# A change to a kernel

A Trainium2 kernel in Tile for eight cores. Each change is traced through the code before it is run; then its result is given, and at the end why.

## The inputs

From the reference program:

~~~python
kernel_name = 'mk_decoder_postln_d1_seqx_r8_4dee4f'
~~~

The reference program's inputs, by name, type and shape, before any split over the cores:

~~~text
x: bfloat16 [16, 56, 128]
ctx_768: bfloat16 [16, 1500, 96]
L0_attn_in_proj_w: bfloat16 [128, 288]
L0_attn_conv_w: bfloat16 [4, 1, 288]
L0_attn_conv_b: bfloat16 [288]
L0_attn_theta: bfloat16 [1, 1, 32, 4, 4]
L0_attn_decay_slopes: bfloat16 [28]
L0_attn_anchor_slopes: bfloat16 [4]
L0_attn_score_scale: bfloat16 [32]
L0_attn_deriv_logits: bfloat16 [3]
L0_attn_norm_scale: bfloat16 [32]
L0_attn_W_re: bfloat16 [16, 4]
L0_attn_W_im: bfloat16 [16, 4]
L0_attn_out_proj_w: bfloat16 [128, 128]
L0_xattn_Wq: bfloat16 [128, 128]
L0_xattn_bq: bfloat16 [128]
L0_xattn_Wk: bfloat16 [96, 128]
L0_xattn_bk: bfloat16 [128]
L0_xattn_Wv: bfloat16 [96, 128]
L0_xattn_bv: bfloat16 [128]
L0_ffn_Wr: bfloat16 [8, 128]
L0_ffn_br: bfloat16 [8]
L0_ffn_W1: bfloat16 [8, 512, 128]
L0_ffn_b1: bfloat16 [8, 512]
L0_ffn_W2: bfloat16 [8, 128, 512]
L0_ffn_b2: bfloat16 [8, 128]
L0_ffn_gamma: bfloat16 [128]
L0_ffn_beta: bfloat16 [128]
~~~

## The kernel

This version passes the check below.

~~~python
import math
import concourse.bass as bass
import concourse.tile as tile
from concourse import mybir
ACT = mybir.ActivationFunctionType
OP = mybir.AluOpType
AX = mybir.AxisListType
F32 = mybir.dt.float32
F16 = mybir.dt.float16
BF = mybir.dt.bfloat16
E = mybir.EngineType
U32 = mybir.dt.uint32
I32 = mybir.dt.int32
SHARD = ("core_a", "core_b", "hbm")
MAGIC = 12582912.0
TWO_PI = 6.283185
T = 128
def input_shard_spec():
    return {
        "x": (SHARD, None, None),
        "ctx_768": (SHARD, None, None),
        "L0_ffn_W1": (SHARD, None, None),
        "L0_ffn_b1": (SHARD, None),
        "L0_ffn_W2": (SHARD, None, None),
    }
def bcast(ap, parts):
    return ap.unsqueeze(0).broadcast_to([parts] + list(ap.shape))
def kernel(tc: tile.TileContext, ins: dict, outs: list) -> None:
    nc = tc.nc
    V, S, G, PE, SY = nc.vector, nc.scalar, nc.gpsimd, nc.tensor, nc.sync
    ins = {k: v[tuple(slice(None) for _ in v.shape)] for k, v in ins.items()}
    A = {k[8:]: v for k, v in ins.items() if k.startswith("L0_attn_")}
    X = {k[9:]: v for k, v in ins.items() if k.startswith("L0_xattn_")}
    Fn = {k[7:]: v for k, v in ins.items() if k.startswith("L0_ffn_")}
    x_in, ctx_in, out = ins["x"], ins["ctx_768"], outs[0][:, :, :]
    groups = [list(range(8))]
    with (
        tc.tile_pool(name="sb", bufs=1) as sb,
        tc.tile_pool(name="ps", bufs=5, space=bass.MemoryType.PSUM) as psf,
        tc.tile_pool(name="psb", bufs=3, space=bass.MemoryType.PSUM) as psb,
        tc.manual_schedule(engines={E.PE, E.Activation, E.DVE, E.SP}),
    ):
        def st(shape, dt, name):
            return sb.tile(shape, dt, name=name)
        def pt(shape, dt, name):
            return psf.tile(shape, dt, name=name, tag="f")
        def pb(shape, dt, name):
            return psb.tile(shape, dt, name=name, tag="b")
        cw = st([128, 4, 288], BF, "cw")
        SY.dma_start(out=cw[:], in_=bcast(A["conv_w"].rearrange("j o c -> j (o c)"), 128))
        w_in = st([128, 288], BF, "w_in")
        S.dma_start(out=w_in[:], in_=A["in_proj_w"])
        S.preload_act_table_set("natural_log_exp_and_others")
        x_bf = st([56, 2, 128], BF, "x_bf")
        SY.dma_start(out=x_bf[:], in_=x_in.rearrange("b l d -> l b d"))
        ssc = st([T, 32], BF, "ssc")
        SY.dma_start(out=ssc[:], in_=bcast(A["score_scale"], T))
        cb = st([1, 288], BF, "cb")
        SY.dma_start(out=cb[:], in_=A["conv_b"].unsqueeze(0))
        th = st([T, 512], BF, "th")
        SY.dma_start(out=th[:], in_=bcast(A["theta"].flatten(), T))
        dl = st([T, 3], BF, "dl")
        SY.dma_start(out=dl[:], in_=bcast(A["deriv_logits"], T))
        w1 = st([128, 4, 128], BF, "w1")
        ctr = st([125, 2, 12, 96], BF, "ctr")
        SY.dma_start(out=ctr[:].rearrange("p b c d -> p b (c d)"), in_=ctx_in.rearrange("b (p c) d -> p b (c d)", c=12))
        SY.dma_start(out=w1[:], in_=Fn["W1"].rearrange("e (p c) d -> p (e c) d", c=4))
        b1 = st([128, 4], BF, "b1")
        SY.dma_start(out=b1[:], in_=Fn["b1"].rearrange("e (p c) -> p (e c)", c=4))
        wq = st([128, 128], BF, "wq")
        SY.dma_start(out=wq[:], in_=X["Wq"])
        wk = st([96, 128], BF, "wk")
        SY.dma_start(out=wk[:], in_=X["Wk"])
        wo = st([128, 128], BF, "wo")
        SY.dma_start(out=wo[:], in_=A["out_proj_w"])
        w2 = st([128, 512], BF, "w2")
        SY.dma_start(out=w2[:], in_=Fn["W2"].rearrange("e d f -> d (e f)"))
        bq = st([128, 1], BF, "bq")
        SY.dma_start(out=bq[:], in_=X["bq"].unsqueeze(1))
        wv = st([96, 128], BF, "wv")
        SY.dma_start(out=wv[:], in_=X["Wv"])
        bvb = st([T, 128], BF, "bvb")
        SY.dma_start(out=bvb[:], in_=bcast(X["bv"], T))
        wr = st([8, 128], BF, "wr")
        SY.dma_start(out=wr[:], in_=Fn["Wr"])
        br = st([T, 8], BF, "br")
        SY.dma_start(out=br[:], in_=bcast(Fn["br"], T))
        b2 = st([8, 128], BF, "b2")
        SY.dma_start(out=b2[:], in_=Fn["b2"])
        gam = st([T, 128], BF, "gam")
        SY.dma_start(out=gam[:], in_=bcast(Fn["gamma"], T))
        bet = st([T, 128], BF, "bet")
        SY.dma_start(out=bet[:], in_=bcast(Fn["beta"], T))
        idb = st([128, 128], BF, "idb")
        V.memset(idb[:], 1.0)
        G.affine_select(out=idb[:], in_=idb[:], pattern=[[1, 128]], compare_op=OP.is_equal,
                        fill=0.0, base=0, channel_multiplier=-1)
        par = st([T, 1], I32, "par")
        G.iota(par[:], pattern=[[0, 1]], base=0, channel_multiplier=1)
        sl = st([T, 32], BF, "sl")
        G.dma_start(out=sl[:, 0:28], in_=bcast(A["decay_slopes"], T))
        G.dma_start(out=sl[:, 28:32], in_=bcast(A["anchor_slopes"], T))
        wri = st([4, 2, 16], BF, "wri")
        nsb = st([4, 2, 4], BF, "nsb")
        x2b = st([T, 128], BF, "x2b")
        V.memset(x2b[:, 127:128], 1.0)
        xT = st([128, 131], BF, "xT")
        V.memset(xT[:], 0.0)
        ones = st([1, 128], BF, "ones")
        V.memset(ones[:], 1.0)
        epst = st([128, 1], F32, "epst")
        V.memset(epst[:], 1e-5)
        hpi = st([T, 1], F32, "hpi")
        V.memset(hpi[:], math.pi / 2)
        lnb = st([128, 1], F32, "lnb")
        V.memset(lnb[:], -10.0 * math.log(2.0))
        tri = st([T, T], BF, "tri")
        V.memset(tri[:], 1.0)
        blk = st([128, 32, 4], BF, "blk")
        V.memset(blk[:], 1.0)
        pos0 = st([T, 1], I32, "pos0")
        V.tensor_scalar(pos0[:], par[:], 63, None, OP.bitwise_and)
        npos = st([T, 32], F32, "npos")
        V.tensor_scalar(npos[:, 0:28], pos0[:].broadcast_to([T, 28]), 55.0, -55.0, OP.min, OP.add)
        V.tensor_scalar(npos[:, 28:32], pos0[:].broadcast_to([T, 4]), 55.0, -1.0, OP.min, OP.mult)
        G.affine_select(out=tri[:], in_=tri[:], pattern=[[1, T]], compare_op=OP.is_ge,
                        fill=0.0, base=0, channel_multiplier=-1)
        G.memset(tri[0:64, 64:128], 0.0)
        wjg = st([128, 4, 128], BF, "wjg")
        G.tensor_tensor(wjg[:], w_in[:, 128:256].unsqueeze(1).broadcast_to([128, 4, 128]), cw[:, :, 128:256], OP.mult)
        for r, k in enumerate(("W_re", "W_im")):
            G.dma_start(out=wri[:, r], in_=A[k].rearrange("(h m) o -> h (m o)", h=4))
        G.dma_start(out=nsb[:], in_=A["norm_scale"].rearrange("(r h m) -> h r m", r=2, h=4))
        pwx = st([T, 32, 4], BF, "pwx")
        pw = st([T, 32], F32, "pw")
        w1m = st([128, 4, 128], BF, "w1m")
        p_xT = pt([128, 2, 64], BF, "p_xT")
        for b in range(2):
            PE.transpose(p_xT[:, b, 0:56], x_bf[:, b], idb[0:56, 0:56])
        wjx = st([128, 4, 128], BF, "wjx")
        wjs = st([128, 4, 32], BF, "wjs")
        V.tensor_tensor(wjs[:], w_in[:, 256:288].unsqueeze(1).broadcast_to([128, 4, 32]), cw[:, :, 256:288], OP.mult)
        V.tensor_tensor(wjx[:], w_in[:, 0:128].unsqueeze(1).broadcast_to([128, 4, 128]), cw[:, :, 0:128], OP.mult)
        V.tensor_copy(xT[:, 3:131].rearrange("d (b l) -> d b l", b=2)[:, :, 0:56], p_xT[:, :, 0:56])
        p_sr = pb([T, 32], F32, "p_sr")
        p_x = pt([T, 128], F32, "p_x")
        p_g = pt([128, T], F32, "p_g")
        for j in range(4):
            PE.matmul(p_sr[:], xT[:, j:j + T], wjs[:, j], start=j == 0, stop=False)
        PE.matmul(p_sr[:], ones[:], cb[:, 256:288], start=False, stop=True)
        for j in range(4):
            PE.matmul(p_x[:], xT[:, j:j + T], wjx[:, j], start=j == 0, stop=False)
        PE.matmul(p_x[:], ones[:], cb[:, 0:128], start=False, stop=True)
        xv = p_x[:]
        na = st([T, 32], F32, "na")
        V.scalar_tensor_tensor(na[:], sl[:], -1.0, sl[:], OP.mult, OP.min)
        spe = st([T, 32], F32, "spe")
        S.activation(spe[:], na[:], ACT.Exp)
        spl = st([T, 32], F32, "spl")
        S.activation(spl[:], spe[:], ACT.Ln, bias=1.0)
        dmx = st([T, 1], F32, "dmx")
        V.tensor_reduce(dmx[:], dl[:], AX.X, OP.max, negate=True)
        s1 = st([T, 32], F32, "s1")
        V.tensor_tensor(s1[:], p_sr[:], ssc[:], OP.mult)
        sp = st([T, 32], F32, "sp")
        V.scalar_tensor_tensor(sp[:], sl[:], 0.0, spl[:], OP.max, OP.add)
        s2 = st([T, 32], F32, "s2")
        V.tensor_scalar(s2[:], s1[:], 20.0, -20.0, OP.min, OP.max)
        dec = st([T, 32], F32, "dec")
        V.tensor_tensor(dec[:], sp[:], npos[:], OP.mult)
        arg = st([T, 32], F32, "arg")
        V.tensor_tensor(arg[:], dec[:], s2[:], OP.add)
        de = st([T, 3], F32, "de")
        dsum = st([T, 1], F32, "dsum")
        S.activation(de[:], dl[:], ACT.Exp, bias=dmx[:], accum_out=dsum[:])
        S.activation(pw[:], arg[:], ACT.Exp)
        S.preload_act_table_set("silu_and_others")
        G.tensor_copy(pwx[:], pw[:].unsqueeze(2).broadcast_to([T, 32, 4]))
        ph = st([T, 4, 128], F32, "ph")
        rr = st([T, 4, 128], F32, "rr")
        uu = st([T, 4, 128], F16, "uu")
        ua = st([T, 4, 128], F16, "ua")
        sc = st([T, 2, 2, 2, 128], BF, "sc")
        rem = st([T, 2, 4, 128], BF, "rem")
        thv = th[:].rearrange("t (k m) -> t m k", m=4)
        for h in range(2):
            hs = slice(2 * h, 2 * h + 2)
            V.scalar_tensor_tensor(ph[:, hs], xv.unsqueeze(1).broadcast_to([T, 2, 128]), 1.0 / (2 * math.pi), thv[:, hs], OP.mult, OP.mult)
        for h in range(2):
            hs = slice(2 * h, 2 * h + 2)
            V.tensor_scalar(rr[:, hs], ph[:, hs], MAGIC, MAGIC, OP.add, OP.subtract)
        V.tensor_tensor(uu[:, 0:2], ph[:, 0:2], rr[:, 0:2], OP.subtract)
        V.tensor_scalar(ua[:, 0:2].bitcast(mybir.dt.int16), uu[:, 0:2].bitcast(mybir.dt.int16), 0x7FFF, None, OP.bitwise_and)
        V.tensor_tensor(uu[:, 2:4], ph[:, 2:4], rr[:, 2:4], OP.subtract)
        V.tensor_scalar(ua[:, 2:4].bitcast(mybir.dt.int16), uu[:, 2:4].bitcast(mybir.dt.int16), 0x7FFF, None, OP.bitwise_and)
        for h in range(2):
            hs = slice(2 * h, 2 * h + 2)
            S.activation(sc[:, h, 1], uu[:, hs], ACT.Sin, scale=TWO_PI)
            S.activation(sc[:, h, 0], ua[:, hs], ACT.Sin, scale=-TWO_PI, bias=hpi[:])
        pl = st([T, 128], F32, "pl")
        V.tensor_scalar(pl[:], xv, de[:, 2:3], de[:, 1:2], OP.mult, OP.subtract)
        pl2 = st([T, 128], F32, "pl2")
        V.tensor_tensor(pl2[:], pl[:], xv, OP.mult)
        pp = st([T, 128], BF, "pp")
        V.scalar_tensor_tensor(pp[:].rearrange("t (k h) -> t k h", h=4), pl2[:].rearrange("t (k h) -> t k h", h=4),
                               de[:, 0:1], pw[:].unsqueeze(2).broadcast_to([T, 32, 4]), OP.subtract, OP.mult)
        p_den = pt([128, T], F32, "p_den")
        PE.matmul(p_den[:], pwx[:].rearrange("t k h -> t (k h)"), tri[:], start=True, stop=True)
        dn = st([128, T], F32, "dn")
        V.tensor_scalar(dn[:], p_den[:], 1e-4, dsum[:], OP.max, OP.mult)
        dn3 = st([128, T], F32, "dn3")
        V.scalar_tensor_tensor(dn3[:], dn[:], 32e-5, dn[:], OP.mult, OP.mult)
        for j in range(4):
            PE.matmul(p_g[:], wjg[:, j], xT[:, j:j + T], start=j == 0, stop=False)
        PE.matmul(p_g[:], cb[:, 128:256], ones[:], start=False, stop=True)
        gt = st([128, T], F32, "gt")
        S.activation(gt[:], p_g[:], ACT.Silu)
        S.preload_act_table_set("natural_log_exp_and_others")
        wns4 = st([4, 8, 4], BF, "wns4")
        G.tensor_tensor(wns4[:], wri[:].rearrange("p r (m o) -> p (r m) o", o=4),
                        nsb[:].rearrange("p r m -> p (r m)").unsqueeze(2).broadcast_to([4, 8, 4]), OP.mult)
        sel = st([4, 32, 4], BF, "sel")
        G.tensor_scalar(sel[:], idb[0:4, 0:4].unsqueeze(1).broadcast_to([4, 32, 4]), -1.0, None, OP.mult)
        G.affine_select(out=blk[:], in_=blk[:], pattern=[[-4, 32], [0, 4]], compare_op=OP.is_ge,
                        fill=0.0, base=0, channel_multiplier=1)
        G.affine_select(out=blk[:], in_=blk[:], pattern=[[4, 32], [0, 4]], compare_op=OP.is_ge,
                        fill=0.0, base=3, channel_multiplier=-1)
        idf = st([128, 128], F32, "idf")
        G.tensor_copy(idf[:], idb[:])
        G.tensor_tensor(w1m[:], w1[:], w1[:, :, 127:128].broadcast_to([128, 4, 128]), OP.subtract)
        G.tensor_copy(w1m[:, :, 127], b1[:])
        cen = st([128, 128], BF, "cen")
        G.tensor_scalar(cen[:], idb[:], -1.0 / 128, None, OP.add)
        bqx = st([128, 128], BF, "bqx")
        G.tensor_copy(bqx[:], bq[:].broadcast_to([128, 128]))
        iot = st([T, 8], F32, "iot")
        G.iota(iot[:], pattern=[[1, 8]], base=0, channel_multiplier=0, allow_small_or_imprecise_dtypes=True)
        p_wn = pb([128, 32], F32, "p_wn")
        PE.matmul(p_wn[:], sel[:].rearrange("p k h -> p (k h)"), wns4[:].rearrange("p r o -> p (r o)"), start=True, stop=True)
        wns = st([128, 8, 4], BF, "wns")
        V.tensor_copy(wns[:].rearrange("p r o -> p (r o)"), p_wn[:])
        bd = st([128, 8, 32, 4], BF, "bd")
        for r in range(2):
            G.tensor_tensor(bd[:, 4 * r:4 * r + 4], blk[:].unsqueeze(1).broadcast_to([128, 4, 32, 4]),
                            wns[:, 4 * r:4 * r + 4].unsqueeze(2).broadcast_to([128, 4, 32, 4]), OP.mult)
        ctxT = st([96, 3, 2, 4, 125], BF, "ctxT")
        def ctx_tr(i):
            p = pb([96, 2, 4, 128], BF, f"p_t{i}")
            for b in range(2):
                for c in range(4):
                    PE.transpose(p[:, b, c, 0:125], ctr[:, b, 4 * i + c], idb[0:125, 0:125])
            return p
        p_t0 = ctx_tr(0)
        for h in range(2):
            V.tensor_tensor(rem[:, h], sc[:, h].rearrange("t r m k -> t (r m) k"), pp[:].unsqueeze(1).broadcast_to([T, 4, 128]), OP.mult)
        num = st([128, 2, 4, T], BF, "num")
        sq = st([128, 2, 4, T], BF, "sq")
        p_n = []
        for h in range(2):
            p = pt([128, 4, T], F32, f"p_n{h}")
            for m in range(4):
                PE.matmul(p[:, m], rem[:, h, m], tri[:], start=True, stop=True)
            p_n.append(p)
        scl = 1.0 / math.sqrt(128.0)
        p_w3 = pb([128, 3, 128], F32, "p_w3")
        PE.matmul(p_w3[:, 0], wq[:], cen[:], start=True, stop=True)
        PE.matmul(p_w3[:, 1], wo[:], idb[:], start=True, stop=True)
        PE.matmul(p_w3[:, 2, 0:96], wk[:], idb[0:96, 0:96], start=True, stop=True)
        w3 = st([128, 3, 128], BF, "w3")
        wqT, woT, wkT = w3[:, 0], w3[:, 1], w3[:, 2, 0:96]
        V.tensor_copy(num[:, 0], p_n[0][:])
        S.copy(w3[:].rearrange("p a b -> p (a b)")[:, 0:352], p_w3[:].rearrange("p a b -> p (a b)")[:, 0:352])
        V.tensor_copy(num[:, 1], p_n[1][:])
        p_a = pb([128, 96], F32, "p_a")
        PE.matmul(p_a[:], wqT, wkT, start=True, stop=True)
        S.activation(sq[:, 0], p_n[0][:], ACT.Square)
        V.tensor_tensor(sq[:, 1], num[:, 1], num[:, 1], OP.mult)
        wa = st([128, 96], BF, "wa")
        S.copy(wa[:], p_a[:])
        cwo = st([128, 2, 96], BF, "cwo")
        p_b = pb([128, 2, 96], F32, "p_b")
        p_y = pt([128, T], F32, "p_y")
        p_ms = pt([128, T], F32, "p_ms")
        blkf = blk[:].rearrange("p k o -> p (k o)")
        order = [(h, r, m) for h in range(2) for r in range(2) for m in range(2)]
        PE.matmul(p_ms[:], idf[:], dn3[:], start=True, stop=False)
        for n, (h, r, m) in enumerate(order[:4]):
            PE.matmul(p_ms[:], blkf, sq[:, h, 2 * r + m], start=False, stop=False)
        PE.matmul(p_b[:, 0], woT, wa[:], start=True, stop=True)
        PE.matmul(p_b[:, 1], bqx[:], wkT, start=True, stop=True)
        for n, (h, r, m) in enumerate(order[4:]):
            PE.matmul(p_ms[:], blkf, sq[:, h, 2 * r + m], start=False, stop=n == 3)
        for n, (h, r, m) in enumerate(order):
            PE.matmul(p_y[:], bd[:, 4 * r + 2 * h + m].rearrange("p k o -> p (k o)"), num[:, h, 2 * r + m], start=n == 0, stop=n == 7)
        V.tensor_copy(cwo[:], p_b[:])
        lv = st([128, T], F32, "lv")
        S.activation(lv[:], p_ms[:], ACT.Ln, scale=2.0 ** -25)
        gr = st([128, T], F32, "gr")
        S.activation(gr[:], lv[:], ACT.Exp, scale=-0.5, bias=lnb[:])
        yg0 = st([128, T], F32, "yg0")
        V.tensor_tensor(yg0[:], p_y[:], gt[:], OP.mult)
        yg = st([128, T], BF, "yg")
        V.tensor_tensor(yg[:], yg0[:], gr[:], OP.mult)
        wrT = st([128, 8], F32, "wrT")
        xTv = xT[:, 3:131]
        p_o = pt([T, 128], F32, "p_o")
        PE.matmul(p_o[:], xTv, idb[:], start=True, stop=False)
        p_q = pt([96, T], F32, "p_q")
        PE.matmul(p_q[:], wa[:], xTv, start=True, stop=False)
        V.tensor_copy(ctxT[:, 0], p_t0[:, :, :, 0:125])
        p_wr = pb([128, 8], BF, "p_wr")
        PE.transpose(p_wr[:], wr[:], idb[0:8, 0:8])
        V.tensor_copy(wrT[:], p_wr[:])
        p_w = pb([128, 8, 128], BF, "p_w")
        for c in range(4):
            PE.transpose(p_w[:, c], w1m[:, c], idb[:])
            PE.transpose(p_w[:, 4 + c], w2[:, c::4], idb[:])
        PE.matmul(p_o[:], yg[:], wo[:], start=False, stop=True)
        PE.matmul(p_q[:], cwo[:, 0], yg[:], start=False, stop=False)
        cnt = [0]
        def stats(src, mid=None):
            i = cnt[0] = cnt[0] + 1
            bs = st([T, 6], F32, f"bs{i}")
            V.bn_stats(bs[:], src)
            mv = st([T, 2], F32, f"mv{i}")
            V.bn_aggr(mv[:], bs[:])
            l = st([T, 1], F32, f"ll{i}")
            S.activation(l[:], mv[:, 1:2], ACT.Ln, bias=epst[:])
            return mv, l
        def rstd(l):
            rs = st([T, 1], F32, f"rs{cnt[0]}")
            S.activation(rs[:], l[:], ACT.Exp, scale=-0.5)
            return rs
        mv1, l1 = stats(p_o[:])
        wsh = st([128, 8, 128], BF, "wsh")
        sd1 = st([T, 1], F32, "sd1")
        S.activation(sd1[:], l1[:], ACT.Exp, scale=0.5)
        rs1 = rstd(l1)
        zc = st([T, 96], BF, "zc")
        V.tensor_scalar(zc[:], cwo[:, 1], sd1[:], None, OP.mult)
        p_t1 = ctx_tr(1)
        PE.matmul(p_q[:], zc[:], idb[:], start=False, stop=True)
        S.copy(wsh[:], p_w[:])
        qk = st([96, T], BF, "qk")
        V.tensor_scalar(qk[:], p_q[:], scl, None, OP.mult)
        wall = st([128, 8, 8, 128], BF, "wall")
        with tc.collective(replica_groups=groups, shared_outs=[wall[:]], sems=1) as cc:
            (recv,) = cc.sems
            inc = cc.remote_dma_broadcast_einops(wall[:].rearrange("p e c f -> p e (c f)"), wsh[:].rearrange("p c f -> p (c f)"),
                                                 remote_sem=recv, repeat="R p f -> S p R f")
            cc.wait_inc(recv, inc, acquire=[wall[:]])
        nm = st([T, 3], F32, "nm")
        nb = st([T, 3], F32, "nb")
        ssum = st([T, 3], F32, "ssum")
        ex = st([T, 12, 125], BF, "ex")
        exT = st([125, 12, T], BF, "exT")
        octT = st([96, 3, T], BF, "octT")
        x1 = st([T, 128], F32, "x1")
        x1v = st([T, 128], F32, "x1v")
        p_O = []
        p_s = []
        def scores(i):
            p = pt([T, 500], F32, f"p_s{i}")
            for b in range(2):
                PE.matmul(p[64 * b:64 * b + 64], qk[:, 64 * b:64 * b + 64], ctxT[:, i, b].rearrange("d c p -> d (c p)"), start=True, stop=True)
            p_s.append(p)
        def smax(i):
            V.tensor_reduce(nm[:, i:i + 1], p_s[i][:], AX.X, OP.max, negate=True)
            if i == 0:
                V.tensor_tensor(nb[:, 0:1], nm[:, 0:1], rs1[:], OP.mult)
            else:
                V.scalar_tensor_tensor(nb[:, i:i + 1], nm[:, i:i + 1], rs1[:], nb[:, i - 1:i], OP.mult, OP.min)
        def sexp(i):
            S.activation(ex[:, 4 * i:4 * i + 4].rearrange("q c p -> q (c p)"), p_s[i][:], ACT.Exp, bias=nb[:, i:i + 1],
                         scale=rs1[:], accum_out=ssum[:, i:i + 1])
        p_e = []
        def extr(i):
            p = pb([125, 4, T], BF, f"p_e{i}")
            for c in range(4):
                PE.transpose(p[:, c], ex[:, 4 * i + c], idb[:])
            p_e.append(p)
        p_oc = []
        def pctx(i):
            p = pt([96, T], F32, f"p_oc{i}")
            for b in range(2):
                for c in range(4):
                    PE.matmul(p[:, 64 * b:64 * b + 64], ctr[:, b, 4 * i + c], exT[:, 4 * i + c, 64 * b:64 * b + 64], start=c == 0, stop=c == 3)
            p_oc.append(p)
        def pv(i):
            p = pt([T, 128], F32, f"p_O{i}")
            PE.matmul(p[:], octT[:, i], wv[:], start=True, stop=True)
            p_O.append(p)
        V.tensor_copy(ctxT[:, 1], p_t1[:, :, :, 0:125])
        scores(0)
        p_t2 = ctx_tr(2)
        scores(1)
        smax(0)
        V.tensor_copy(ctxT[:, 2], p_t2[:, :, :, 0:125])
        sexp(0)
        scores(2)
        smax(1)
        sexp(1)
        smax(2)
        sexp(2)
        V.tensor_scalar(x1[:], p_o[:], mv1[:, 0:1], rs1[:], OP.subtract, OP.mult)
        extr(0)
        V.tensor_copy(exT[:, 0:4], p_e[0][:])
        extr(1)
        V.tensor_tensor(x1v[:], x1[:], bvb[:], OP.add)
        pctx(0)
        V.tensor_copy(exT[:, 4:8], p_e[1][:])
        V.tensor_copy(octT[:, 0], p_oc[0][:])
        extr(2)
        pctx(1)
        V.tensor_copy(exT[:, 8:12], p_e[2][:])
        pv(0)
        ff = st([T, 2], F32, "ff")
        S.activation(ff[:], nb[:, 0:2], ACT.Exp, scale=-1.0, bias=nb[:, 2:3])
        S.copy(octT[:, 1], p_oc[1][:])
        pctx(2)
        pv(1)
        sa = st([T, 3], F32, "sa")
        V.scalar_tensor_tensor(sa[:, 0:1], ssum[:, 0:1], ff[:, 0:1], ssum[:, 2:3], OP.mult, OP.add)
        V.scalar_tensor_tensor(sa[:, 1:2], ssum[:, 1:2], ff[:, 1:2], sa[:, 0:1], OP.mult, OP.add)
        V.reciprocal(sa[:, 2:3], sa[:, 1:2])
        fr = st([T, 2], F32, "fr")
        V.tensor_scalar(fr[:], ff[:], sa[:, 2:3], None, OP.mult)
        S.copy(octT[:, 2], p_oc[2][:])
        a0 = st([T, 128], F32, "a0")
        V.scalar_tensor_tensor(a0[:], p_O[0][:], fr[:, 0:1], x1v[:], OP.mult, OP.add)
        a1 = st([T, 128], F32, "a1")
        V.scalar_tensor_tensor(a1[:], p_O[1][:], fr[:, 1:2], a0[:], OP.mult, OP.add)
        pv(2)
        r2 = st([T, 128], F32, "r2")
        V.scalar_tensor_tensor(r2[:], p_O[2][:], sa[:, 2:3], a1[:], OP.mult, OP.add)
        mv2, l2 = stats(r2[:])
        rs2 = rstd(l2)
        V.tensor_scalar(x2b[:, 0:127], r2[:, 0:127], mv2[:, 0:1], rs2[:], OP.subtract, OP.mult)
        x2 = st([T, 128], F32, "x2")
        V.tensor_scalar(x2[:], r2[:], mv2[:, 0:1], rs2[:], OP.subtract, OP.mult)
        xbt = st([T, 128], F32, "xbt")
        G.tensor_tensor(xbt[:], x2[:], bet[:], OP.add)
        p_x2b = pt([128, T], BF, "p_x2b")
        PE.transpose(p_x2b[:], x2b[:], idb[:])
        x2T = st([128, T], BF, "x2T")
        S.copy(x2T[:], p_x2b[:])
        p_x2 = pt([128, T], F32, "p_x2")
        PE.transpose(p_x2[:], x2[:], idf[:])
        x2Tf = st([128, T], F32, "x2Tf")
        V.tensor_copy(x2Tf[:], p_x2[:])
        hT = st([128, 8, 4, T], BF, "hT")
        p_h = [None] * 8
        def first(e):
            p_h[e] = pt([128, 4, T], F32, f"p_h{e}")
            for c in range(4):
                PE.matmul(p_h[e][:, c], wall[:, e, c], x2T[:], start=True, stop=True)
        def relu(e, eng):
            if eng is S:
                S.activation(hT[:, e], p_h[e][:], ACT.Relu)
            else:
                V.tensor_scalar(hT[:, e], p_h[e][:], 0.0, None, OP.max)
        p_oe = [None] * 8
        def second(e):
            p_oe[e] = pb([T, 128], F32, f"p_oe{e}")
            for c in range(4):
                PE.matmul(p_oe[e][:], hT[:, e, c], wall[:, e, 4 + c], start=c == 0, stop=c == 3)
        first(0)
        p_lg = pt([T, 8], F32, "p_lg")
        PE.matmul(p_lg[:], x2Tf[:], wrT[:], start=True, stop=True)
        first(1)
        first(2)
        lg = st([T, 8], F32, "lg")
        V.tensor_tensor(lg[:], p_lg[:], br[:], OP.add)
        mx = st([T, 8], F32, "mx")
        V.max(mx[:], lg[:])
        nm1 = st([T, 1], F32, "nm1")
        V.tensor_scalar(nm1[:], mx[:, 0:1], -1.0, None, OP.mult)
        ix = st([T, 8], U32, "ix")
        V.max_index(ix[:], mx[:], lg[:])
        relu(0, S)
        ew = st([T, 1], F32, "ew")
        S.activation(ew[:], mx[:, 1:2], ACT.Exp, bias=nm1[:])
        relu(1, V)
        ixf = st([T, 2], F32, "ixf")
        V.tensor_copy(ixf[:], ix[:, 0:2])
        ew1 = st([T, 1], F32, "ew1")
        V.tensor_scalar(ew1[:], ew[:], 1.0, None, OP.add)
        tw1 = st([T, 2], F32, "tw1")
        V.reciprocal(tw1[:, 0:1], ew1[:])
        relu(2, S)
        V.tensor_tensor(tw1[:, 1:2], tw1[:, 0:1], ew[:], OP.mult)
        ra = st([T, 8], F32, "ra")
        rb = st([T, 8], F32, "rb")
        rw = st([T, 8], F32, "rw")
        rwb = st([T, 8], BF, "rwb")
        V.tensor_scalar(ra[:], iot[:], ixf[:, 0:1], tw1[:, 0:1], OP.is_equal, OP.mult)
        V.tensor_scalar(rb[:], iot[:], ixf[:, 1:2], tw1[:, 1:2], OP.is_equal, OP.mult)
        V.tensor_tensor(rw[:], ra[:], rb[:], OP.add)
        V.tensor_tensor(rwb[:], ra[:], rb[:], OP.add)
        second(0)
        first(3)
        second(1)
        first(4)
        p_rT = pt([8, T], BF, "p_rT")
        PE.transpose(p_rT[:], rwb[:], idb[:])
        rT = st([8, T], BF, "rT")
        relu(3, S)
        S.copy(rT[:], p_rT[:])
        acc = x2
        def combine(e, acc):
            nacc = st([T, 128], F32, f"acc{e}")
            V.scalar_tensor_tensor(nacc[:], p_oe[e][:], rw[:, e:e + 1], acc[:], OP.mult, OP.add)
            return nacc
        relu(4, V)
        acc = combine(0, acc)
        second(2)
        first(5)
        acc = combine(1, acc)
        relu(5, S)
        acc = combine(2, acc)
        second(3)
        first(6)
        p_b2 = pt([T, 128], F32, "p_b2")
        PE.matmul(p_b2[:], rT[:], b2[:], start=True, stop=True)
        relu(6, S)
        acc = combine(3, acc)
        second(4)
        first(7)
        acc2 = st([T, 128], F32, "accb")
        V.tensor_tensor(acc2[:], p_b2[:], acc[:], OP.add)
        acc = acc2
        relu(7, S)
        second(5)
        acc = combine(4, acc)
        second(6)
        acc = combine(5, acc)
        second(7)
        acc = combine(6, acc)
        acc = combine(7, acc)
        mv3, l3 = stats(acc[:])
        rs3 = rstd(l3)
        y4 = st([T, 128], F32, "y4")
        V.scalar_tensor_tensor(y4[:], acc[:], mv3[:, 0:1], gam[:], OP.subtract, OP.mult)
        y5 = st([T, 128], F32, "y5")
        V.scalar_tensor_tensor(y5[:], y4[:], rs3[:], xbt[:], OP.mult, OP.add)
        mv4, l4 = stats(y5[:])
        rs4 = rstd(l4)
        mine = st([T, 128], BF, "mine")
        V.tensor_scalar(mine[:], y5[:], mv4[:, 0:1], rs4[:], OP.subtract, OP.mult)
        every = st([T, 8, 128], BF, "every")
        with tc.collective(replica_groups=groups, shared_outs=[every[:]], sems=1) as cc:
            (recv,) = cc.sems
            inc = cc.remote_dma_broadcast_einops(every[:], mine[:], remote_sem=recv, repeat="R p f -> S p R f")
            cc.wait_inc(recv, inc, acquire=[every[:]])
        for b in range(2):
            (SY, S)[b].dma_start(out=out.rearrange("(r b) l d -> b l r d", b=2)[b], in_=every[64 * b:64 * b + 56])
~~~

## The check

Each version is built for the chip and then run in the instruction-level simulator with its race detector on. The run must end, and the outputs must be finite and agree with the reference within bounds. A version can fail by a data race, a semaphore race, a deadlock, NaN or inf, wrong values, a read of memory that it has not written, or a refusal by the build. The simulator fills memory that was never written with NaN and refuses most reads of bytes that still belong to an earlier tile. Tile gives a tile its slot at its first write; tiles of one tag take their slots in the order in which the code first writes them, while other ready work may be reordered; a deadlock over slots is found when the kernel is built. The race detector takes semaphore waits and drains, with what follows from them, as order. Queue order serves between TensorE's matmuls and transposes, except in the row-tile case below; on another engine it does not order a compute instruction's write after an earlier compute instruction's read, whatever the distance. It also counts as data races, when nothing orders them, two engines on one PSUM bank and 32-partition quadrant, reads included; two matmuls from different row tiles of one tiling mode into one bank and quadrant; and two Pool instructions in which different Q7 cores both read or both write the same 16 partitions, the cores being counted from each operand's start partition. A wait on an engine's compute instruction covers its earlier compute instructions. Most reads of SBUF or PSUM bytes last written under another tensor's name are refused, padding included.

## Change 1, to the kernel above

~~~diff
--- before.py
+++ after.py
@@ -53,14 +53,13 @@
         S.preload_act_table_set("natural_log_exp_and_others")
         x_bf = st([56, 2, 128], BF, "x_bf")
         SY.dma_start(out=x_bf[:], in_=x_in.rearrange("b l d -> l b d"))
+        sl = st([T, 32], BF, "sl")
+        SY.dma_start(out=sl[:, 0:28], in_=bcast(A["decay_slopes"], T))
+        SY.dma_start(out=sl[:, 28:32], in_=bcast(A["anchor_slopes"], T))
         ssc = st([T, 32], BF, "ssc")
         SY.dma_start(out=ssc[:], in_=bcast(A["score_scale"], T))
-        cb = st([1, 288], BF, "cb")
-        SY.dma_start(out=cb[:], in_=A["conv_b"].unsqueeze(0))
         th = st([T, 512], BF, "th")
         SY.dma_start(out=th[:], in_=bcast(A["theta"].flatten(), T))
-        dl = st([T, 3], BF, "dl")
-        SY.dma_start(out=dl[:], in_=bcast(A["deriv_logits"], T))
         w1 = st([128, 4, 128], BF, "w1")
         ctr = st([125, 2, 12, 96], BF, "ctr")
         SY.dma_start(out=ctr[:].rearrange("p b c d -> p b (c d)"), in_=ctx_in.rearrange("b (p c) d -> p b (c d)", c=12))
@@ -91,15 +90,18 @@
         SY.dma_start(out=gam[:], in_=bcast(Fn["gamma"], T))
         bet = st([T, 128], BF, "bet")
         SY.dma_start(out=bet[:], in_=bcast(Fn["beta"], T))
+        pool_order = tc.manual_schedule(engines={E.Pool})
+        pool_order.__enter__()
         idb = st([128, 128], BF, "idb")
         V.memset(idb[:], 1.0)
         G.affine_select(out=idb[:], in_=idb[:], pattern=[[1, 128]], compare_op=OP.is_equal,
                         fill=0.0, base=0, channel_multiplier=-1)
         par = st([T, 1], I32, "par")
         G.iota(par[:], pattern=[[0, 1]], base=0, channel_multiplier=1)
-        sl = st([T, 32], BF, "sl")
-        G.dma_start(out=sl[:, 0:28], in_=bcast(A["decay_slopes"], T))
-        G.dma_start(out=sl[:, 28:32], in_=bcast(A["anchor_slopes"], T))
+        cb = st([1, 288], BF, "cb")
+        G.dma_start(out=cb[:], in_=A["conv_b"].unsqueeze(0))
+        dl = st([T, 3], BF, "dl")
+        G.dma_start(out=dl[:], in_=bcast(A["deriv_logits"], T))
         wri = st([4, 2, 16], BF, "wri")
         nsb = st([4, 2, 4], BF, "nsb")
         x2b = st([T, 128], BF, "x2b")
@@ -123,16 +125,20 @@
         npos = st([T, 32], F32, "npos")
         V.tensor_scalar(npos[:, 0:28], pos0[:].broadcast_to([T, 28]), 55.0, -55.0, OP.min, OP.add)
         V.tensor_scalar(npos[:, 28:32], pos0[:].broadcast_to([T, 4]), 55.0, -1.0, OP.min, OP.mult)
+        wz = st([128, 128], BF, "wz")
+        V.memset(wz[:], 0.0)
         G.affine_select(out=tri[:], in_=tri[:], pattern=[[1, T]], compare_op=OP.is_ge,
                         fill=0.0, base=0, channel_multiplier=-1)
         G.memset(tri[0:64, 64:128], 0.0)
         wjg = st([128, 4, 128], BF, "wjg")
         G.tensor_tensor(wjg[:], w_in[:, 128:256].unsqueeze(1).broadcast_to([128, 4, 128]), cw[:, :, 128:256], OP.mult)
+        idf = st([128, 128], F32, "idf")
+        cen = st([128, 128], BF, "cen")
+        G.tensor_scalar(cen[:], idb[:], -1.0 / 128, None, OP.add)
         for r, k in enumerate(("W_re", "W_im")):
             G.dma_start(out=wri[:, r], in_=A[k].rearrange("(h m) o -> h (m o)", h=4))
         G.dma_start(out=nsb[:], in_=A["norm_scale"].rearrange("(r h m) -> h r m", r=2, h=4))
         pwx = st([T, 32, 4], BF, "pwx")
-        pw = st([T, 32], F32, "pw")
         w1m = st([128, 4, 128], BF, "w1m")
         p_xT = pt([128, 2, 64], BF, "p_xT")
         for b in range(2):
@@ -142,40 +148,39 @@
         V.tensor_tensor(wjs[:], w_in[:, 256:288].unsqueeze(1).broadcast_to([128, 4, 32]), cw[:, :, 256:288], OP.mult)
         V.tensor_tensor(wjx[:], w_in[:, 0:128].unsqueeze(1).broadcast_to([128, 4, 128]), cw[:, :, 0:128], OP.mult)
         V.tensor_copy(xT[:, 3:131].rearrange("d (b l) -> d b l", b=2)[:, :, 0:56], p_xT[:, :, 0:56])
+        na = st([T, 32], F32, "na")
+        V.scalar_tensor_tensor(na[:], sl[:], -1.0, sl[:], OP.mult, OP.min)
         p_sr = pb([T, 32], F32, "p_sr")
         p_x = pt([T, 128], F32, "p_x")
         p_g = pt([128, T], F32, "p_g")
         for j in range(4):
             PE.matmul(p_sr[:], xT[:, j:j + T], wjs[:, j], start=j == 0, stop=False)
         PE.matmul(p_sr[:], ones[:], cb[:, 256:288], start=False, stop=True)
+        PE.matmul(p_x[:], ones[:], cb[:, 0:128], start=True, stop=False)
         for j in range(4):
-            PE.matmul(p_x[:], xT[:, j:j + T], wjx[:, j], start=j == 0, stop=False)
-        PE.matmul(p_x[:], ones[:], cb[:, 0:128], start=False, stop=True)
+            PE.matmul(p_x[:], xT[:, j:j + T], wjx[:, j], start=False, stop=j == 3)
         xv = p_x[:]
-        na = st([T, 32], F32, "na")
-        V.scalar_tensor_tensor(na[:], sl[:], -1.0, sl[:], OP.mult, OP.min)
         spe = st([T, 32], F32, "spe")
         S.activation(spe[:], na[:], ACT.Exp)
         spl = st([T, 32], F32, "spl")
         S.activation(spl[:], spe[:], ACT.Ln, bias=1.0)
+        sp = st([T, 32], F32, "sp")
+        V.scalar_tensor_tensor(sp[:], sl[:], 0.0, spl[:], OP.max, OP.add)
+        s1 = st([T, 32], F32, "s1")
+        V.tensor_tensor(s1[:], p_sr[:], ssc[:], OP.mult)
+        dec = st([T, 32], F32, "dec")
+        V.tensor_tensor(dec[:], sp[:], npos[:], OP.mult)
+        s2 = st([T, 32], F32, "s2")
+        V.tensor_scalar(s2[:], s1[:], 20.0, -20.0, OP.min, OP.max)
         dmx = st([T, 1], F32, "dmx")
         V.tensor_reduce(dmx[:], dl[:], AX.X, OP.max, negate=True)
-        s1 = st([T, 32], F32, "s1")
-        V.tensor_tensor(s1[:], p_sr[:], ssc[:], OP.mult)
-        sp = st([T, 32], F32, "sp")
-        V.scalar_tensor_tensor(sp[:], sl[:], 0.0, spl[:], OP.max, OP.add)
-        s2 = st([T, 32], F32, "s2")
-        V.tensor_scalar(s2[:], s1[:], 20.0, -20.0, OP.min, OP.max)
-        dec = st([T, 32], F32, "dec")
-        V.tensor_tensor(dec[:], sp[:], npos[:], OP.mult)
         arg = st([T, 32], F32, "arg")
         V.tensor_tensor(arg[:], dec[:], s2[:], OP.add)
         de = st([T, 3], F32, "de")
         dsum = st([T, 1], F32, "dsum")
         S.activation(de[:], dl[:], ACT.Exp, bias=dmx[:], accum_out=dsum[:])
-        S.activation(pw[:], arg[:], ACT.Exp)
+        S.activation(pwx[:], arg[:].unsqueeze(2).broadcast_to([T, 32, 4]), ACT.Exp)
         S.preload_act_table_set("silu_and_others")
-        G.tensor_copy(pwx[:], pw[:].unsqueeze(2).broadcast_to([T, 32, 4]))
         ph = st([T, 4, 128], F32, "ph")
         rr = st([T, 4, 128], F32, "rr")
         uu = st([T, 4, 128], F16, "uu")
@@ -189,33 +194,27 @@
         for h in range(2):
             hs = slice(2 * h, 2 * h + 2)
             V.tensor_scalar(rr[:, hs], ph[:, hs], MAGIC, MAGIC, OP.add, OP.subtract)
+        pl = st([T, 128], F32, "pl")
+        pl2 = st([T, 128], F32, "pl2")
+        pp = st([T, 128], BF, "pp")
         V.tensor_tensor(uu[:, 0:2], ph[:, 0:2], rr[:, 0:2], OP.subtract)
+        V.tensor_scalar(pl[:], xv, de[:, 2:3], de[:, 1:2], OP.mult, OP.subtract)
         V.tensor_scalar(ua[:, 0:2].bitcast(mybir.dt.int16), uu[:, 0:2].bitcast(mybir.dt.int16), 0x7FFF, None, OP.bitwise_and)
         V.tensor_tensor(uu[:, 2:4], ph[:, 2:4], rr[:, 2:4], OP.subtract)
+        V.tensor_tensor(pl2[:], pl[:], xv, OP.mult)
         V.tensor_scalar(ua[:, 2:4].bitcast(mybir.dt.int16), uu[:, 2:4].bitcast(mybir.dt.int16), 0x7FFF, None, OP.bitwise_and)
         for h in range(2):
             hs = slice(2 * h, 2 * h + 2)
             S.activation(sc[:, h, 1], uu[:, hs], ACT.Sin, scale=TWO_PI)
             S.activation(sc[:, h, 0], ua[:, hs], ACT.Sin, scale=-TWO_PI, bias=hpi[:])
-        pl = st([T, 128], F32, "pl")
-        V.tensor_scalar(pl[:], xv, de[:, 2:3], de[:, 1:2], OP.mult, OP.subtract)
-        pl2 = st([T, 128], F32, "pl2")
-        V.tensor_tensor(pl2[:], pl[:], xv, OP.mult)
-        pp = st([T, 128], BF, "pp")
-        V.scalar_tensor_tensor(pp[:].rearrange("t (k h) -> t k h", h=4), pl2[:].rearrange("t (k h) -> t k h", h=4),
-                               de[:, 0:1], pw[:].unsqueeze(2).broadcast_to([T, 32, 4]), OP.subtract, OP.mult)
+        V.scalar_tensor_tensor(pp[:], pl2[:], de[:, 0:1], pwx[:].rearrange("t k h -> t (k h)"), OP.subtract, OP.mult)
         p_den = pt([128, T], F32, "p_den")
         PE.matmul(p_den[:], pwx[:].rearrange("t k h -> t (k h)"), tri[:], start=True, stop=True)
-        dn = st([128, T], F32, "dn")
-        V.tensor_scalar(dn[:], p_den[:], 1e-4, dsum[:], OP.max, OP.mult)
-        dn3 = st([128, T], F32, "dn3")
-        V.scalar_tensor_tensor(dn3[:], dn[:], 32e-5, dn[:], OP.mult, OP.mult)
         for j in range(4):
             PE.matmul(p_g[:], wjg[:, j], xT[:, j:j + T], start=j == 0, stop=False)
         PE.matmul(p_g[:], cb[:, 128:256], ones[:], start=False, stop=True)
         gt = st([128, T], F32, "gt")
         S.activation(gt[:], p_g[:], ACT.Silu)
-        S.preload_act_table_set("natural_log_exp_and_others")
         wns4 = st([4, 8, 4], BF, "wns4")
         G.tensor_tensor(wns4[:], wri[:].rearrange("p r (m o) -> p (r m) o", o=4),
                         nsb[:].rearrange("p r m -> p (r m)").unsqueeze(2).broadcast_to([4, 8, 4]), OP.mult)
@@ -225,16 +224,8 @@
                         fill=0.0, base=0, channel_multiplier=1)
         G.affine_select(out=blk[:], in_=blk[:], pattern=[[4, 32], [0, 4]], compare_op=OP.is_ge,
                         fill=0.0, base=3, channel_multiplier=-1)
-        idf = st([128, 128], F32, "idf")
-        G.tensor_copy(idf[:], idb[:])
-        G.tensor_tensor(w1m[:], w1[:], w1[:, :, 127:128].broadcast_to([128, 4, 128]), OP.subtract)
-        G.tensor_copy(w1m[:, :, 127], b1[:])
-        cen = st([128, 128], BF, "cen")
-        G.tensor_scalar(cen[:], idb[:], -1.0 / 128, None, OP.add)
         bqx = st([128, 128], BF, "bqx")
         G.tensor_copy(bqx[:], bq[:].broadcast_to([128, 128]))
-        iot = st([T, 8], F32, "iot")
-        G.iota(iot[:], pattern=[[1, 8]], base=0, channel_multiplier=0, allow_small_or_imprecise_dtypes=True)
         p_wn = pb([128, 32], F32, "p_wn")
         PE.matmul(p_wn[:], sel[:].rearrange("p k h -> p (k h)"), wns4[:].rearrange("p r o -> p (r o)"), start=True, stop=True)
         wns = st([128, 8, 4], BF, "wns")
@@ -243,6 +234,12 @@
         for r in range(2):
             G.tensor_tensor(bd[:, 4 * r:4 * r + 4], blk[:].unsqueeze(1).broadcast_to([128, 4, 32, 4]),
                             wns[:, 4 * r:4 * r + 4].unsqueeze(2).broadcast_to([128, 4, 32, 4]), OP.mult)
+        G.tensor_copy(idf[:], idb[:])
+        G.tensor_tensor(w1m[:], w1[:], w1[:, :, 127:128].broadcast_to([128, 4, 128]), OP.subtract)
+        G.tensor_copy(w1m[:, :, 127], b1[:])
+        iot = st([T, 8], F32, "iot")
+        G.iota(iot[:], pattern=[[1, 8]], base=0, channel_multiplier=0, allow_small_or_imprecise_dtypes=True)
+        pool_order.__exit__(None, None, None)
         ctxT = st([96, 3, 2, 4, 125], BF, "ctxT")
         def ctx_tr(i):
             p = pb([96, 2, 4, 128], BF, f"p_t{i}")
@@ -250,9 +247,22 @@
                 for c in range(4):
                     PE.transpose(p[:, b, c, 0:125], ctr[:, b, 4 * i + c], idb[0:125, 0:125])
             return p
+        scl = 1.0 / math.sqrt(128.0)
+        p_w3 = pb([128, 3, 128], F32, "p_w3")
+        PE.matmul(p_w3[:, 0], wq[:], cen[:], start=True, stop=True)
+        PE.matmul(p_w3[:, 1], wo[:], idb[:], start=True, stop=True)
+        PE.matmul(p_w3[:, 2, 0:96], wk[:], idb[0:96, 0:96], start=True, stop=True)
+        w3 = st([128, 3, 128], BF, "w3")
+        wqT, woT, wkT = w3[:, 0], w3[:, 1], w3[:, 2, 0:96]
+        S.copy(w3[:].rearrange("p a b -> p (a b)")[:, 0:352], p_w3[:].rearrange("p a b -> p (a b)")[:, 0:352])
+        S.preload_act_table_set("natural_log_exp_and_others")
         p_t0 = ctx_tr(0)
         for h in range(2):
             V.tensor_tensor(rem[:, h], sc[:, h].rearrange("t r m k -> t (r m) k"), pp[:].unsqueeze(1).broadcast_to([T, 4, 128]), OP.mult)
+        dn = st([128, T], F32, "dn")
+        V.tensor_scalar(dn[:], p_den[:], 1e-4, dsum[:], OP.max, OP.mult)
+        dn3 = st([128, T], F32, "dn3")
+        V.scalar_tensor_tensor(dn3[:], dn[:], 32e-5, dn[:], OP.mult, OP.mult)
         num = st([128, 2, 4, T], BF, "num")
         sq = st([128, 2, 4, T], BF, "sq")
         p_n = []
@@ -261,15 +271,7 @@
             for m in range(4):
                 PE.matmul(p[:, m], rem[:, h, m], tri[:], start=True, stop=True)
             p_n.append(p)
-        scl = 1.0 / math.sqrt(128.0)
-        p_w3 = pb([128, 3, 128], F32, "p_w3")
-        PE.matmul(p_w3[:, 0], wq[:], cen[:], start=True, stop=True)
-        PE.matmul(p_w3[:, 1], wo[:], idb[:], start=True, stop=True)
-        PE.matmul(p_w3[:, 2, 0:96], wk[:], idb[0:96, 0:96], start=True, stop=True)
-        w3 = st([128, 3, 128], BF, "w3")
-        wqT, woT, wkT = w3[:, 0], w3[:, 1], w3[:, 2, 0:96]
         V.tensor_copy(num[:, 0], p_n[0][:])
-        S.copy(w3[:].rearrange("p a b -> p (a b)")[:, 0:352], p_w3[:].rearrange("p a b -> p (a b)")[:, 0:352])
         V.tensor_copy(num[:, 1], p_n[1][:])
         p_a = pb([128, 96], F32, "p_a")
         PE.matmul(p_a[:], wqT, wkT, start=True, stop=True)
@@ -293,6 +295,7 @@
         for n, (h, r, m) in enumerate(order):
             PE.matmul(p_y[:], bd[:, 4 * r + 2 * h + m].rearrange("p k o -> p (k o)"), num[:, h, 2 * r + m], start=n == 0, stop=n == 7)
         V.tensor_copy(cwo[:], p_b[:])
+        V.tensor_copy(ctxT[:, 0], p_t0[:, :, :, 0:125])
         lv = st([128, T], F32, "lv")
         S.activation(lv[:], p_ms[:], ACT.Ln, scale=2.0 ** -25)
         gr = st([128, T], F32, "gr")
@@ -307,14 +310,10 @@
         PE.matmul(p_o[:], xTv, idb[:], start=True, stop=False)
         p_q = pt([96, T], F32, "p_q")
         PE.matmul(p_q[:], wa[:], xTv, start=True, stop=False)
-        V.tensor_copy(ctxT[:, 0], p_t0[:, :, :, 0:125])
         p_wr = pb([128, 8], BF, "p_wr")
         PE.transpose(p_wr[:], wr[:], idb[0:8, 0:8])
         V.tensor_copy(wrT[:], p_wr[:])
-        p_w = pb([128, 8, 128], BF, "p_w")
-        for c in range(4):
-            PE.transpose(p_w[:, c], w1m[:, c], idb[:])
-            PE.transpose(p_w[:, 4 + c], w2[:, c::4], idb[:])
+        p_t1 = ctx_tr(1)
         PE.matmul(p_o[:], yg[:], wo[:], start=False, stop=True)
         PE.matmul(p_q[:], cwo[:, 0], yg[:], start=False, stop=False)
         cnt = [0]
@@ -333,22 +332,19 @@
             return rs
         mv1, l1 = stats(p_o[:])
         wsh = st([128, 8, 128], BF, "wsh")
+        V.tensor_copy(ctxT[:, 1], p_t1[:, :, :, 0:125])
         sd1 = st([T, 1], F32, "sd1")
         S.activation(sd1[:], l1[:], ACT.Exp, scale=0.5)
         rs1 = rstd(l1)
         zc = st([T, 96], BF, "zc")
         V.tensor_scalar(zc[:], cwo[:, 1], sd1[:], None, OP.mult)
-        p_t1 = ctx_tr(1)
+        p_t2 = ctx_tr(2)
         PE.matmul(p_q[:], zc[:], idb[:], start=False, stop=True)
-        S.copy(wsh[:], p_w[:])
+        S.copy(ctxT[:, 2], p_t2[:, :, :, 0:125])
         qk = st([96, T], BF, "qk")
         V.tensor_scalar(qk[:], p_q[:], scl, None, OP.mult)
+        p_w = pb([128, 8, 128], BF, "p_w")
         wall = st([128, 8, 8, 128], BF, "wall")
-        with tc.collective(replica_groups=groups, shared_outs=[wall[:]], sems=1) as cc:
-            (recv,) = cc.sems
-            inc = cc.remote_dma_broadcast_einops(wall[:].rearrange("p e c f -> p e (c f)"), wsh[:].rearrange("p c f -> p (c f)"),
-                                                 remote_sem=recv, repeat="R p f -> S p R f")
-            cc.wait_inc(recv, inc, acquire=[wall[:]])
         nm = st([T, 3], F32, "nm")
         nb = st([T, 3], F32, "nb")
         ssum = st([T, 3], F32, "ssum")
@@ -390,14 +386,20 @@
             p = pt([T, 128], F32, f"p_O{i}")
             PE.matmul(p[:], octT[:, i], wv[:], start=True, stop=True)
             p_O.append(p)
-        V.tensor_copy(ctxT[:, 1], p_t1[:, :, :, 0:125])
         scores(0)
-        p_t2 = ctx_tr(2)
         scores(1)
+        scores(2)
         smax(0)
-        V.tensor_copy(ctxT[:, 2], p_t2[:, :, :, 0:125])
+        for c in range(4):
+            PE.transpose(p_w[:, c], w1m[:, c], idb[:])
+            PE.transpose(p_w[:, 4 + c], w2[:, c::4], idb[:])
+        S.copy(wsh[:], p_w[:])
+        with tc.collective(replica_groups=groups, shared_outs=[wall[:]], sems=1) as cc:
+            (recv,) = cc.sems
+            inc = cc.remote_dma_broadcast_einops(wall[:].rearrange("p e c f -> p e (c f)"), wsh[:].rearrange("p c f -> p (c f)"),
+                                                 remote_sem=recv, repeat="R p f -> S p R f")
+            cc.wait_inc(recv, inc, acquire=[wall[:]])
         sexp(0)
-        scores(2)
         smax(1)
         sexp(1)
         smax(2)
@@ -412,16 +414,16 @@
         V.tensor_copy(octT[:, 0], p_oc[0][:])
         extr(2)
         pctx(1)
-        V.tensor_copy(exT[:, 8:12], p_e[2][:])
         pv(0)
         ff = st([T, 2], F32, "ff")
         S.activation(ff[:], nb[:, 0:2], ACT.Exp, scale=-1.0, bias=nb[:, 2:3])
         S.copy(octT[:, 1], p_oc[1][:])
-        pctx(2)
-        pv(1)
         sa = st([T, 3], F32, "sa")
         V.scalar_tensor_tensor(sa[:, 0:1], ssum[:, 0:1], ff[:, 0:1], ssum[:, 2:3], OP.mult, OP.add)
         V.scalar_tensor_tensor(sa[:, 1:2], ssum[:, 1:2], ff[:, 1:2], sa[:, 0:1], OP.mult, OP.add)
+        V.tensor_copy(exT[:, 8:12], p_e[2][:])
+        pctx(2)
+        pv(1)
         V.reciprocal(sa[:, 2:3], sa[:, 1:2])
         fr = st([T, 2], F32, "fr")
         V.tensor_scalar(fr[:], ff[:], sa[:, 2:3], None, OP.mult)
~~~

### Trace

1. Hunks in order.
- `sl` loads move from `G` to `SY`, while `cb` and `dl` move from `SY` to `G`.
- `pool_order = tc.manual_schedule(engines={E.Pool})` is entered before `idb` and left after `iot`.
- New `wz` [128,128] BF is memset. `cen` moves earlier. The `idf` declaration moves earlier, its copy later.
- `pw` is gone; `pwx` is written by `S.activation` with a broadcast input.
- `na` moves up. The `p_x` group starts with the `cb` matmul. `sp`, `s1`, `dec`, `s2`, `dmx` are permuted.
- `pl` and `pl2` are interleaved with `uu`/`ua`; `pp` reads `pwx`.
- `dn`/`dn3` move after `rem`. `p_w3`, its copy and the table preload come before `p_t0`.
- `ctxT[:, 0]`, `p_t1`, `p_t2`, `p_w` and the wall collective are reordered; `ctxT[:, 2]` is copied by `S`.
- `scores(2)` moves before `smax(0)`; the `exT[:, 8:12]` copy, `pctx(2)` and `pv(1)` move after `sa`.

2. Loads. Is each moved operand written before its first read in code order? `sl[:, 0:28]` and `sl[:, 28:32]` fill all 32 columns on `SY` before `na` reads them. `cb` is first read by `PE.matmul(p_sr[:], ones[:], cb[:, 256:288]...)` and `dl` by `dmx`; both DMAs are issued well above. Both are plain copies, legal on the software queue. Tile derives the completion waits from the tile accesses.

3. Pool order. Pool now runs idb select, `par`, DMAs, `tri` select and memset, `wjg`, `cen`, the `wri`/`nsb` DMAs, `wns4`, `sel`, two `blk` selects, `bqx`, two `bd`, `idf`, `w1m`, `iot`. Can this order form a cycle with the in-order engines? The one wait out and back is `bd`, which needs `wns` from DVE, which needs `p_wn` from PE, which needs `sel` and `wns4`; both are earlier on Pool. DVE reaches the `wns` copy after `pp`, which needs `pwx` from ScalarE, and that chain no longer contains a Pool copy. PE reaches `p_wn` after the `p_g` matmuls, which need `wjg`, also earlier on Pool. The code order itself satisfies every data edge, so only slot waits could break it (steps 7 and 8).

4. Pool cores. Each Pool compute operand starts at partition 0, `tri[0:64, 64:128]`, `wns4` and `sel` included. Core k therefore serves the same partitions in every pair, and the different-core case does not arise. `cen` and `idf` both only read `idb`.

5. `pw` removal. The old readers were the Pool copy and `pp`; both are gone or rewritten. `S.activation(pwx[:], arg[:].unsqueeze(2).broadcast_to([T, 32, 4]), ACT.Exp)` writes 128 bf16 values, each `arg[k]` repeated four times. Flattened, index 4k+h carries pw[k], which is what `pp` took through its `(k h)` view. Is the bf16 weight too coarse? `pp` was already rounded to bf16, and the denominator already used the bf16 `pwx`. One further relative rounding of about 2^-9 enters, now shared by numerator and denominator. That is small beside the existing bf16 path.

6. `p_x` group. The first matmul is now `ones`/`cb[:, 0:128]` with `start=True`, covering all 128 columns and T=128 partitions. The four j trips follow with `start=False`, and j=3 stops. The Trainium skill's PSUM page has the first flag clear the bits over the bank and quadrants written, so the j=0..3 products add onto the bias. No other group shares that bank. The sum equals the old one apart from order.

7. Tag "b", three slots. Write order: `p_sr`, `p_wn`, `p_w3`, `p_t0`, `p_a`, `p_b`, `p_wr`, `p_t1`, `p_t2`, `p_w`, `p_e0..2`, `p_oe`.
- `p_sr` ends at `s1`, `p_wn` at `wns`, `p_w3` at `S.copy(w3...)`, all above `p_t0`.
- `p_t0` lives across `p_a` and `p_b`: three at most, and `p_a` ends at `wa` before `p_b` is written.
- `p_t0` and `p_b` end before `p_wr`. `p_wr` ends at `wrT` before `p_t1`; `p_t1` ends at the `ctxT[:, 1]` copy before `p_t2`; `p_t2` ends at `S.copy(ctxT[:, 2]...)` before `p_w`.
- `p_w` ends at `S.copy(wsh[:], p_w[:])` before `extr(0)`. `p_e2` ends later than before, yet still far above `second(0)`.
No first write depends on a reader that comes later in the code.

8. Tag "f", five slots. `p_xT` ends at the `xT` copy. `p_x` ends at `pl2`. `p_den` now lives until `dn`, which stands before the `p_n` matmuls; `p_g` ends at `gt`. At `p_n0` nothing else need be live. Then `p_ms` and `p_y` follow once `p_n0`, `p_n1` have been read by `num` and `sq`. With `p_o` and `p_q` added, the count is four. Does the early `scores(2)` overfill? `p_q` ends at `qk`, read before `scores(0)`. Live are `p_o`, `p_s0`, `p_s1`, `p_s2`: four. `x1` later frees `p_o`. For `pctx`/`pv`, `p_oc1` ends before `pctx(2)`, and `p_O0`, `p_oc2`, `p_O1` make three. It fits.

9. In-order engines late in the code. DVE's `sa` needs `ssum` and `ff` from ScalarE; `ff` needs only `nb`. ScalarE's `octT[:, 1]` copy precedes `pv(1)` and needs `pctx(1)`, which needs `exT[:, 4:8]`, copied earlier. `pctx(2)` follows the moved `exT[:, 8:12]` copy. `reciprocal` still follows `sa[:, 1:2]`.

10. ScalarE operands. `ctxT[:, 2]` and `p_t2[:, :, :, 0:125]` are both [96,2,4,125]; ScalarE may read bf16 PSUM and writes SBUF here. The pads 125..127 are not read. The `w3` copy now runs under the silu set; the ScalarE page says copy is filler in every set. `Square`, `Ln` and `Exp` follow the new preload point; `Sin` and `Silu` precede it.

11. `dn`, `idf`, `wz`. `p_ms` reads `idf` and `dn3`, both written earlier in code. `idf` is merely named early; its first write is the Pool copy. `wz` is written and never read, 256 bytes per partition against 128 saved from `pw`, so it is harmless.

12. Collective. `wsh` is written by one copy before the broadcast, and `wall` is first read by `first(0)`, after the `wait_inc` with `acquire=[wall[:]]`. The statements and their single semaphore are unchanged, all cores follow the same order, and only the position shifts. Which engine carries the waits is not printed; between the new position and `first(0)` nothing feeds `wsh`, so no cycle shows.

13. Weighing. No certain fault appears. The riskiest new access is the ScalarE-written `pwx` shared by PE and DVE; the broadcast line fills exactly the 128 columns both read. A residual doubt is the nested `manual_schedule`, whose handling is not printed. The forecast is that the version should pass.

Verdict before the run: it passes the check (chance of passing: 86 in 100).

### Result

The version passed the check.

## Why change 1 passed

A near version read memory that it had not written, or went out of bounds:

~~~text
concourse.bass_interp.WorkerFailure: Worker process crashed during simulation: 1 (exit code 1), 2 (exit code 1), 3 (exit code 1), 4 (exit code 1), 5 (exit code 1), 6 (exit code 1), 7 (exit code 1), 8 (exit code 1)
Worker 1 raised RuntimeError: Attempt to read data for sbuf tensor exT_423 (id: 104) accessed memory that's uninitialized
(The other workers' errors are in this exception's `raised`, and on stderr.)
~~~

From that version to this one:

~~~diff
--- before.py
+++ after.py
@@ -419,10 +419,10 @@
         S.activation(ff[:], nb[:, 0:2], ACT.Exp, scale=-1.0, bias=nb[:, 2:3])
         S.copy(octT[:, 1], p_oc[1][:])
-        pctx(2)
-        pv(1)
         sa = st([T, 3], F32, "sa")
         V.scalar_tensor_tensor(sa[:, 0:1], ssum[:, 0:1], ff[:, 0:1], ssum[:, 2:3], OP.mult, OP.add)
         V.scalar_tensor_tensor(sa[:, 1:2], ssum[:, 1:2], ff[:, 1:2], sa[:, 0:1], OP.mult, OP.add)
         V.tensor_copy(exT[:, 8:12], p_e[2][:])
+        pctx(2)
+        pv(1)
         V.reciprocal(sa[:, 2:3], sa[:, 1:2])
         fr = st([T, 2], F32, "fr")
~~~

The easiest place to break was the move of the third softmax group's transposed weights. `pctx(2)` multiplies `ctr` by `exT[:, 4 * i + c, ...]` with i = 2, so it reads chunks 8 to 11. Their only writer is `V.tensor_copy(exT[:, 8:12], p_e[2][:])`, which the change moved below the `sa` lines.

Tile builds a read-after-write wait from the write that the code has already traced, so the writer must stand before the reader. Here `pctx(2)` and `pv(1)` were moved below the copy, and the PE matmuls wait on it.

The near version left both calls above the copy. Its run stopped with a read of `exT_423` that is "uninitialized". The message does not name the slice. It must be 8:12, because `exT[:, 0:4]` and `exT[:, 4:8]` are copied before `pctx(0)` and `pctx(1)`, and the one hunk differs only in this order. The code and the message decide the rule. The simulator pass settles nothing about the chip.

The slots also hold: in code order at most two tiles of tag "b" (`p_t0` beside `p_a` or `p_b`, of three slots) and four of tag "f" (`p_o` and the three `p_s`, of five) are live at once in the changed stretches. Settled fact: `cc.wait_inc` holds later accesses of `wall`, first read in `first(0)`.

The trace in hindsight. The forecast was right. Step 9 decided it with "`pctx(2)` follows the moved `exT[:, 8:12]` copy", though step 13 ranked `pwx` as the riskiest access instead.

Step 10 is false in "`Square`, `Ln` and `Exp` follow the new preload point": `spe`, `spl`, `de` and `pwx` use `Exp` or `Ln` before it, under the first `natural_log_exp_and_others` preload; only the later ones follow.

Step 4: the `affine_select` for `idb` writes `idb` in place. The full-tile Pool instructions that only read it are those that write `cen` and `idf`; the conclusion on start partitions stands.

Step 13's doubt about the nested `manual_schedule` rested on unprinted handling; the pass settles that it builds and runs. Step 12 left the carrier of the collective's waits open; by the settled facts `cc.wait_inc` by default holds no engine.

To carry over. When a copy that fills one slice of a shared tile is moved later in Tile code, check that every reader of that slice, here `pctx(2)`, still comes after it in code order.
